# A change to a kernel

A Trainium2 kernel in Tile for eight cores. Each change is traced through the code before it is run; then its result is given, and at the end why.

## The inputs

From the reference program:

~~~python
kernel_name = 'mk_seq_preln_d2_jaxref_r8_2521b6'
~~~

The reference program's inputs, by name, type and shape, before any split over the cores:

~~~text
L0_attn_x: bfloat16 [2, 1024, 128]
L0_attn_w_qkv: bfloat16 [384, 128]
L0_attn_w_proj: bfloat16 [128, 128]
L0_attn_b_proj: bfloat16 [128]
L0_attn_w_dwc: bfloat16 [128, 3]
L0_attn_b_dwc: bfloat16 [128]
L0_ffn_router_w: bfloat16 [8, 128]
L0_ffn_w1: bfloat16 [8, 128, 512]
L0_ffn_w2: bfloat16 [8, 512, 128]
L1_attn_Wa: bfloat16 [128, 128]
L1_attn_Wx: bfloat16 [128, 128]
L1_attn_ba: bfloat16 [128]
L1_attn_bx: bfloat16 [128]
L1_attn_Lam: bfloat16 [128]
L1_ffn_router_scale: bfloat16 [128]
L1_ffn_router_w: bfloat16 [128, 8]
L1_ffn_gating_w: bfloat16 [8, 2, 256, 128]
L1_ffn_linear_w: bfloat16 [8, 256, 128]
L1_ffn_per_expert_scale: bfloat16 [8]
~~~

## The kernel

This version passes the check below.

~~~python
import math
from contextlib import ExitStack
from concourse import bass, mybir
fp32 = mybir.dt.float32
bf16 = mybir.dt.bfloat16
f16 = mybir.dt.float16
f32r = mybir.dt.float32r
A = mybir.AluOpType
F = mybir.ActivationFunctionType
X = mybir.AxisListType.X
ET = mybir.EngineType
LN8 = math.log(8.0)
EPS = 1e-6
def input_shard_spec():
    return {"L0_attn_x": ("core_a", ("core_b", "hbm"), None)}
def kernel(tc, ins, outs):
    nc = tc.nc
    pe, act, dve, pool = nc.tensor, nc.scalar, nc.vector, nc.gpsimd
    groups = [list(range(8))]
    P = 128
    with (
        tc.sbuf_pool(name="const", bufs=1) as cp,
        tc.sbuf_pool(name="work", bufs=1) as wp,
        tc.sbuf_pool(name="rot", bufs=4) as rp,
        tc.psum_pool(name="psum", bufs=1) as pp,
        tc.manual_schedule(engines={ET.PE, ET.Activation, ET.DVE, ET.Pool, ET.SP}),
    ):
        def ps(name, tag="m", dt=fp32, cols=512):
            return pp.tile([P, cols], dt, name=name, tag=tag, bufs={"m": 2, "h": 4, "y": 2}[tag])
        x = cp.tile([P, 2, P], bf16, name="x")
        nc.sync.dma_start(out=x[:], in_=ins["L0_attn_x"][0, :, :].rearrange("(j p) c -> p j c", j=2))
        wqkv = cp.tile([P, 3, P], bf16, name="wqkv")
        nc.scalar.dma_start(out=wqkv[:], in_=ins["L0_attn_w_qkv"][:, :].rearrange("(k o) c -> o k c", o=P))
        junk = cp.tile([P, 512], bf16, name="junk")
        dve.memset(junk[:], 0.5)
        dum = wp.tile([P, 1], fp32, name="dum")
        act.activation(dum[:], junk[:, 0:1], F.Exp)
        pid = nc.vector.partition_id()
        sts = cp.tile([P, 8, 9], fp32, name="sts")
        dve.memset(sts[:], 0.0)
        dve.memset(sts[:, :, 8:9], 1e-5 * P)
        cols = cp.tile([P, 4], bf16, name="cols")
        gat = cp.tile([P, 8, 2, 2, P], bf16, name="gat")
        w1 = cp.tile([P, 8, 512], bf16, name="w1")
        w2 = cp.tile([P, 8, 4, P], bf16, name="w2")
        lin = cp.tile([P, 8, 2, P], bf16, name="lin")
        wproj = cp.tile([P, P], bf16, name="wproj")
        nc.scalar.dma_start(out=wproj[:], in_=ins["L0_attn_w_proj"][:, :])
        rw0 = cp.tile([8, P], bf16, name="rw0")
        nc.sync.dma_start(out=rw0[:], in_=ins["L0_ffn_router_w"][:, :])
        wdwc = cp.tile([P, 3], bf16, name="wdwc")
        nc.sync.dma_start(out=wdwc[:], in_=ins["L0_attn_w_dwc"][:, :])
        bdwc = cp.tile([P, 1], bf16, name="bdwc")
        nc.scalar.dma_start(out=bdwc[:], in_=ins["L0_attn_b_dwc"][:].unsqueeze(1))
        bproj = cp.tile([1, P], bf16, name="bproj")
        nc.scalar.dma_start(out=bproj[:], in_=ins["L0_attn_b_proj"][:].unsqueeze(0))
        nc.scalar.dma_start(out=cols[:, 2:3], in_=ins["L1_attn_Lam"][:].unsqueeze(1))
        for e in (0, 4):
            nc.sync.dma_start(
                out=gat[:, e : e + 4], in_=ins["L1_ffn_gating_w"][e : e + 4, :, :, :].rearrange("e j (h k) d -> h e j k d", k=2)
            )
        def w1_load(e):
            nc.sync.dma_start(out=w1[:, e : e + 2], in_=ins["L0_ffn_w1"][e : e + 2, :, :].rearrange("e c h -> c e h"))
        def w2_load(e):
            nc.sync.dma_start(
                out=w2[:, e : e + 2], in_=ins["L0_ffn_w2"][e : e + 2, :, :].rearrange("e (p k) c -> p e k c", k=4)
            )
        w1_load(0)
        w2_load(0)
        wa = cp.tile([P, 2, P], bf16, name="wa")
        rw1 = cp.tile([P, 8], bf16, name="rw1")
        pes = cp.tile([P, 8], bf16, name="pes")
        idf = cp.tile([P, P], fp32, name="idf")
        pool.memset(idf[:], 0.0)
        pool.affine_select(
            out=idf[:], in_=idf[:], compare_op=A.not_equal, fill=1.0, base=0, pattern=[[-1, P]], channel_multiplier=1
        )
        idb = cp.tile([P, P], bf16, name="idb")
        dve.tensor_copy(idb[:], idf[:])
        nhalf = cp.tile([P, 2], fp32, name="nhalf")
        pool.memset(nhalf[:], -0.5)
        pidp = nc.gpsimd.partition_id()
        class LN:
            def __init__(self, name, src, i0, xn=None, pt=None, xT=None):
                self.mv = wp.tile([P, 2, 2], fp32, name="mv" + name)
                self.rs = wp.tile([P, 2], fp32, name="rs" + name)
                self.src, self.i0, self.xn, self.pt, self.xT = src, i0, xn, pt, xT
            def bn(self, j):
                dve.bn_stats(sts[:, self.i0 + j, :6], self.src[j])
            def ag(self, j):
                dve.bn_aggr(self.mv[:, j], sts[:, self.i0 + j])
                pool.tensor_tensor(self.rs[:, j : j + 1], self.mv[:, j, 1:2], nhalf[:, 0:1], A.pow)
            def nrm(self, j):
                dve.tensor_scalar(
                    self.xn[:, j], self.src[j], self.mv[:, j, 0:1], self.rs[:, j : j + 1], A.subtract, A.mult
                )
            def ap(self, j):
                self.nrm(j)
                self.tp(j)
            def tp(self, j):
                pe.transpose(self.pt[j][:, :P], self.xn[:, j], idf[:])
            def co(self, j):
                dve.tensor_copy(self.xT[:, j * P : (j + 1) * P], self.pt[j][:, :P])
        def top2(lg, j, name, tscale):
            mx = wp.tile([P, 8], fp32, name=f"mx{name}{j}")
            dve.max(mx[:], lg)
            d = wp.tile([P, 1], fp32, name=f"d{name}{j}")
            dve.tensor_tensor(d[:], mx[:, 0:1], mx[:, 1:2], A.subtract)
            th = wp.tile([P, 1], fp32, name=f"th{name}{j}")
            act.activation(th[:], d[:], F.Tanh, scale=tscale)
            g2 = wp.tile([P, 8], fp32, name=f"g2{name}{j}")
            dve.tensor_scalar(g2[:], lg, mx[:, 1:2], 0.5, A.is_ge, A.mult)
            sg = wp.tile([P, 8], fp32, name=f"sg{name}{j}")
            dve.tensor_scalar(sg[:], lg, mx[:, 0:1], 0.5, A.is_ge, A.subtract)
            if name == "s":
                dve.tensor_tensor(g2[:], g2[:], pes[:], A.mult)
            dve.scalar_tensor_tensor(sg[:], sg[:], 2.0, g2[:], A.mult, A.mult)
            def fin():
                cm = wp.tile([P, 8], fp32, name=f"cm{name}{j}")
                dve.scalar_tensor_tensor(cm[:], sg[:], th[:], g2[:], A.mult, A.add)
                return cm
            return fin
        def warm(t, n, c=512):
            for _ in range(n):
                pe.matmul(t[:, :c], junk[:, :P], junk[:, :c], start=True, stop=True, skip_group_check=True)
        lam = cp.tile([P, 1], fp32, name="lam")
        pt_ = [ps("pt") for _ in range(2)]
        warm(pt_[1], 7)
        pw = ps("pw", "y", dt=bf16, cols=1024)
        for k in range(3):
            pe.transpose(pw[:, k * P : (k + 1) * P], wqkv[:, k], idb[:])
        xn1 = wp.tile([P, 2, P], fp32, name="xn1")
        xnT = wp.tile([P, 2, P], f32r, name="xnT")
        ln1 = LN("a", [x[:, 0], x[:, 1]], 0, xn1, pt_, xnT[:].rearrange("p j t -> p (j t)"))
        for j in range(2):
            ln1.bn(j)
            ln1.ag(j)
        v1 = wp.tile([P, 2, 129], f32r, name="v1")
        pool.tensor_scalar(v1[:, :, 128:129], idf[:, 0:2].unsqueeze(2), 0.0, 1.0, A.mult, A.add)
        epsc = cp.tile([P, 1], fp32, name="epsc")
        pool.memset(epsc[:], EPS)
        mask = cp.tile([P, 16, 8], fp32, name="mask")
        pool.memset(mask[:], 0.0)
        pool.affine_select(
            out=mask[:], in_=mask[:], compare_op=A.is_gt, fill=1.0, base=-7, pattern=[[-8, 16], [0, 8]], channel_multiplier=1
        )
        pool.affine_select(
            out=mask[:], in_=mask[:], compare_op=A.is_ge, fill=0.0, base=0, pattern=[[-8, 16], [0, 8]], channel_multiplier=1
        )
        A1 = cp.tile([P, 10, 11], fp32, name="A1")
        pool.memset(A1[:], 0.0)
        coll = ExitStack()
        cc = coll.enter_context(tc.collective(replica_groups=groups, shared_outs=[A1[:]], sems=1))
        maskeps = cp.tile([P, P], fp32, name="maskeps")
        pool.tensor_scalar(maskeps[:], mask[:].rearrange("p a b -> p (a b)"), EPS, None, A.mult)
        zero = cp.tile([P, 256], fp32, name="zero")
        pool.memset(zero[:], 0.0)
        onesb = cp.tile([1, P], bf16, name="onesb")
        pool.memset(onesb[:], 1.0)
        onesf = cp.tile([1, P], f32r, name="onesf")
        pool.tensor_copy(onesf[:], onesb[:])
        tinyb = cp.tile([1, 258], bf16, name="tinyb")
        pool.memset(tinyb[:], 1e-30)
        ztab = cp.tile([P, 9], fp32, name="ztab")
        pool.memset(ztab[:], 1.0)
        pool.memset(ztab[:, 0:9:4], 0.0)
        A2 = cp.tile([P, 8, 2], fp32, name="A2")
        cs = cp.tile([P, 9], fp32, name="cs")
        pool.memset(cs[:], 0.0)
        every_ = [cp.tile([64, 8, 2 * P], bf16, name=f"every{j}") for j in range(2)]
        wT = cp.tile([P, 384], f32r, name="wT")
        act.copy(wT[:], pw[:, :384])
        for j in range(2):
            ln1.ap(j)
        for j in range(2):
            ln1.co(j)
        pkk = [ps("pkk", "h") for _ in range(2)]
        pvv = ps("pvv", "h")
        pq = ps("pq", "h")
        for j in range(2):
            pe.matmul(pkk[j][:, :P], xnT[:, j], wT[:, 128:256], start=True, stop=True)
        for j in range(2):
            pe.matmul(pvv[:, j * P : (j + 1) * P], xnT[:, j], wT[:, 256:384], start=True, stop=True)
        pe.matmul(pq[:, :256], wT[:, 0:128], xnT[:].rearrange("p j t -> p (j t)"), start=True, stop=True)
        pw2 = ps("pw2", "y", dt=bf16, cols=1024)
        pe.transpose(pw2[:, :128], wproj[:], idb[:])
        pe.transpose(pw2[:, 128:136], rw0[:], idb[:8, :8])
        wT2 = cp.tile([P, 136], f32r, name="wT2")
        k1 = wp.tile([P, 2, P], fp32, name="k1")
        k2 = wp.tile([P, 2, P], fp32, name="k2")
        k3 = wp.tile([P, 32, 8], fp32, name="k3")
        ksr = wp.tile([P, 32], fp32, name="ksr")
        kh = wp.tile([P, 32, 8], f32r, name="kh")
        hs2 = [slice(0, 16), slice(16, 32)]
        for j in range(2):
            dve.tensor_scalar(k1[:, j], pkk[j][:, :P], 0.0, EPS, A.max, A.add)
        for j in range(2):
            act.activation(k2[:, j], k1[:, j], F.Square)
        act.copy(v1[:, :, :128], pvv[:, :256].rearrange("p (j c) -> p j c", j=2))
        for j in range(2):
            dve.tensor_tensor(k3[:, hs2[j]].rearrange("p h d -> p (h d)"), k2[:, j], k1[:, j], A.mult)
        for j in range(2):
            dve.tensor_reduce(ksr[:, hs2[j]], k3[:, hs2[j]], X, A.add)
        for j in range(2):
            dve.reciprocal(ksr[:, hs2[j]], ksr[:, hs2[j]])
        for j in range(2):
            dve.tensor_tensor(kh[:, hs2[j]], k3[:, hs2[j]], ksr[:, hs2[j]].unsqueeze(2).broadcast_to([P, 16, 8]), A.mult)
        q1 = wp.tile([P, 256], fp32, name="q1")
        act.activation(q1[:], pq[:, :256], F.Relu)
        q2 = wp.tile([P, 256], fp32, name="q2")
        act.activation(q2[:], q1[:], F.Square, bias=epsc[:])
        q3 = wp.tile([P, 258], f32r, name="q3")
        pay1 = wp.tile([P, 11], fp32, name="pay1")
        dve.scalar_tensor_tensor(q3[:, 1:257], q1[:], EPS, q2[:], A.add, A.mult)
        dve.tensor_copy(pay1[:, 9:11], q3[:, 1:257:255])
        idr = cp.tile([P, P], f32r, name="idr")
        pool.tensor_copy(idr[:], idf[:])
        dw = cp.tile([P, 3], fp32, name="dw")
        pool.tensor_copy(dw[:], wdwc[:])
        pool.tensor_scalar(dw[:, 1:2], dw[:, 1:2], 1.0, None, A.add)
        bdr = cp.tile([P, 1], f32r, name="bdr")
        pool.tensor_copy(bdr[:], bdwc[:])
        gT = cp.tile([P, 8, 2, 2, P], bf16, name="gT")
        def gat_t(e):
            pg = ps("pg", "h", dt=bf16, cols=1024)
            for i in range(8):
                pe.transpose(pg[:, i * P : (i + 1) * P], gat[:, e + i // 4, (i // 2) % 2, i % 2], idb[:])
            act.copy(gT[:, e : e + 2].rearrange("p e j k h -> p (e j k h)"), pg[:])
        pk_ = ps("pk", "y")
        gat_t(0)
        gat_t(2)
        warm(pk_, 2)
        pk = pk_
        khv = kh[:].rearrange("p (j h) d -> p j (h d)", j=2)
        for j in range(2):
            pe.matmul(pk[:, :129], khv[:, j], v1[:, j], start=(j == 0), stop=(j == 1))
        gat_t(4)
        px_ = [ps("px") for _ in range(2)]
        warm(px_[1], 2)
        km = wp.tile([P, 16, 8], fp32, name="km")
        dve.tensor_tensor(km[:], pk[:, :128].rearrange("p (h e) -> p h e", e=8), mask[:], A.mult)
        dve.tensor_copy(pay1[:, 8:9], pk[:, 128:129])
        dve.tensor_reduce(pay1[:, 0:8], km[:].rearrange("p h e -> p e h"), X, A.add)
        inc = cc.remote_dma_broadcast_einops(A1[:, 1:9, :], pay1[:], remote_sem=cc.sems[0], repeat="R p f -> S p R f")
        cc.wait_inc(cc.sems[0], inc, acquire=[A1[:]])
        coll.close()
        dve.memset(w1[0:1, 2, 0:1], 0.0)
        dve.tensor_copy(wT2[:], pw2[:, :136])
        w1_load(2)
        w2_load(2)
        w1_load(4)
        w2_load(4)
        w1_load(6)
        w2_load(6)
        nc.sync.dma_start(out=wa[:, 0], in_=ins["L1_attn_Wa"][:, :])
        nc.sync.dma_start(out=wa[:, 1], in_=ins["L1_attn_Wx"][:, :])
        for i, k in ((0, "L1_attn_ba"), (1, "L1_attn_bx"), (3, "L1_ffn_router_scale")):
            nc.sync.dma_start(out=cols[:, i : i + 1], in_=ins[k][:].unsqueeze(1))
        nc.sync.dma_start(out=rw1[:], in_=ins["L1_ffn_router_w"][:, :])
        nc.sync.dma_start(out=pes[:], in_=ins["L1_ffn_per_expert_scale"][:].unsqueeze(0).broadcast_to([P, 8]))
        for e in (0, 4):
            nc.sync.dma_start(
                out=lin[:, e : e + 4], in_=ins["L1_ffn_linear_w"][e : e + 4, :, :].rearrange("e (h k) d -> h e k d", k=2)
            )
        wpj = cp.tile([P, 3, P], f32r, name="wpj")
        for s in range(3):
            dve.tensor_scalar(wpj[:, s], wT2[:, :128].bitcast(fp32), dw[:, s : s + 1], None, A.mult)
        rw0h = cp.tile([P, 8], bf16, name="rw0h")
        pool.tensor_copy(rw0h[:], wT2[:, 128:136].bitcast(fp32))
        pb = ps("pb", "y")
        pe.matmul(pb[:1, :P], bdr[:], wT2[:, :128], start=True, stop=False)
        pe.matmul(pb[:1, :P], onesb[:, :1], bproj[:], start=False, stop=True)
        brow = cp.tile([1, P], f32r, name="brow")
        act.copy(brow[:], pb[:1, :P])
        gat_t(6)
        pool.tensor_scalar(lam[:], cols[:, 2:3], -40.0, None, A.max)
        act.activation(lam[:], lam[:], F.Exp, scale=-1.0)
        act.activation(lam[:], lam[:], F.Ln, bias=1.0)
        act.activation(dum[:], epsc[:], F.Gelu)
        pd = ps("pd", "h")
        pn = ps("pn", "h")
        pe.matmul(pd[:, :258], onesb[:], tinyb[:], start=True, stop=False, skip_group_check=True)
        kvs = wp.tile([P, 9], fp32, name="kvs")
        g4 = (pid // 4) * 4
        dve.tensor_reduce(kvs[:], A1[:, bass.ds(g4 + 1, 4), 0:9].rearrange("p s f -> p f s"), X, A.add)
        ksd = wp.tile([P, 16], f32r, name="ksd")
        dve.scalar_tensor_tensor(
            ksd[:], mask[:, :, 0], kvs[:, 8:9], maskeps[:].rearrange("p (a b) -> p a b", b=8)[:, :, 0], A.mult, A.add
        )
        pr = ps("pr", "h")
        pde = ps("pde", "h")
        rd = wp.tile([P, 2, 16], fp32, name="rd")
        rdx = wp.tile([P, 2, 16, 8], f32r, name="rdx")
        for j in range(2):
            pe.matmul(pde[:, 16 * j : 16 * j + 16], q3[:, 1 + j * P : 1 + (j + 1) * P], ksd[:], start=True, stop=True)
        kvw = wp.tile([P, 16, 8], f32r, name="kvw")
        ksw = wp.tile([P, P], f32r, name="ksw")
        pool.tensor_tensor(q3[:, 0:1], A1[:, bass.ds(pidp, 1), 10], ztab[:, bass.ds(pidp, 1)], A.mult)
        pool.tensor_tensor(q3[:, 257:258], A1[:, bass.ds(pidp + 2, 1), 9], ztab[:, bass.ds(pidp + 1, 1)], A.mult)
        dve.tensor_tensor(kvw[:], mask[:], kvs[:, 0:8].unsqueeze(1).broadcast_to([P, 16, 8]), A.mult)
        pe.matmul(pn[:, :258], kvw[:].rearrange("p h e -> p (h e)"), q3[:], start=True, stop=True)
        def rcp(j):
            dve.reciprocal(rd[:, j], pde[:, 16 * j : 16 * j + 16])
            (dve, pool)[j].tensor_copy(rdx[:, j], rd[:, j].unsqueeze(2).broadcast_to([P, 16, 8]))
            pe.matmul(
                pr[:, j * P : (j + 1) * P], rdx[:, j].rearrange("p h e -> p (h e)"), idr[:], start=True, stop=True
            )
        rcp(0)
        dve.scalar_tensor_tensor(ksw[:], mask[:].rearrange("p a b -> p (a b)"), kvs[:, 8:9], maskeps[:], A.mult, A.add)
        pe.matmul(pd[:, :258], ksw[:], q3[:], start=False, stop=True, skip_group_check=True)
        rcp(1)
        for j in range(2):
            pe.matmul(px_[j][:, :P], idb[:], x[:, j], start=True, stop=False, skip_group_check=True)
            pe.matmul(px_[j][:, :P], onesf[:], brow[:], start=False, stop=False, skip_group_check=True)
        pt2_ = [ps("pt2", "y") for _ in range(2)]
        warm(pt2_[1], 7, 128)
        rden = wp.tile([P, 258], fp32, name="rden")
        rex = wp.tile([P, 256], fp32, name="rex")
        oT = wp.tile([P, 258], f32r, name="oT")
        act.copy(rex[:, :P], pr[:, :P])
        act.copy(rex[:, P:], pr[:, P:256])
        edges = (slice(0, 130, 129), slice(257, 258))
        def norm_den(j):
            dve.reciprocal(rden[:, edges[j]], pd[:, edges[j]])
            dve.tensor_tensor(oT[:, edges[j]], pn[:, edges[j]], rden[:, edges[j]], A.mult)
        def conv(j, a, b):
            dve.tensor_tensor(oT[:, a:b], pn[:, a:b], rex[:, a - 1 : b - 1], A.mult)
            for k in range(3):
                pe.matmul(
                    px_[j][:, :P], oT[:, j * P + k : j * P + k + P], wpj[:, k], start=False, stop=(k == 2), skip_group_check=True
                )
        xn2 = wp.tile([P, 2, P], fp32, name="xn2")
        xT2 = wp.tile([P, 256], f16, name="xT2")
        ln2 = LN("b", [px_[j][:, :P] for j in range(2)], 2, xn2, pt2_, xT2)
        norm_den(0)
        norm_den(1)
        conv(0, 1, 129)
        warm(pt2_[1], 7, 128)
        ln2.bn(0)
        ln2.ag(0)
        conv(1, 130, 257)
        ln2.ap(0)
        acc = wp.tile([P, 2, P], fp32, name="acc")
        xT2l = wp.tile([P, 256], f16, name="xT2l")
        units = [(j, e) for j in range(2) for e in range(8)]
        hs_, py_, cm0, plg_ = {}, {}, {}, {}
        w1v = w1[:].rearrange("p e (h k) -> p e k h", k=4)
        def mm1(u):
            j, e = units[u]
            ph = ps("ph", "h")
            for k in range(4):
                pe.matmul(ph[:, k * P : (k + 1) * P], w1v[:, e, k], xT2[:, j * P : (j + 1) * P], start=True, stop=True)
            hs = rp.tile([P, 512], f16, name="hs")
            act.activation(hs[:], ph[:], F.Gelu)
            hs_[u] = hs
        def mm2(u):
            j, e = units[u]
            py_[u] = ps("py", "h" if u > 13 else "y" if u % 2 else "m")
            for k in range(4):
                pe.matmul(py_[u][:, :P], hs_[u][:, k * P : (k + 1) * P], w2[:, e, k], start=(k == 0), stop=(k == 3))
        def comb0(u):
            j, e = units[u]
            dve.scalar_tensor_tensor(acc[:, j], py_[u][:, :P], cm0[j][:, e : e + 1], acc[:, j], A.mult, A.add)
        def logits0(j):
            c = slice(j * P, (j + 1) * P)
            plg_[j] = ps("plg", "h" if j == 0 else "m")
            pe.matmul(plg_[j][:, :8], xT2[:, c], rw0h[:], start=True, stop=False)
            pe.matmul(plg_[j][:, :8], xT2l[:, c], rw0h[:], start=False, stop=True)
        act.copy(acc[:, 0], px_[0][:, :P])
        ln2.co(0)
        mm1(0)
        dve.tensor_tensor(xT2l[:, :P], pt2_[0][:, :P], xT2[:, :P], A.subtract)
        ln2.bn(1)
        ln2.ag(1)
        mm1(1)
        logits0(0)
        fin = top2(plg_[0][:, 0:8], 0, "r", 0.5)
        mm1(2)
        mm2(0)
        ln2.nrm(1)
        cm0[0] = fin()
        cc = coll.enter_context(tc.collective(replica_groups=groups, shared_outs=[A2[:]], sems=1))
        abias = cp.tile([P, 1], fp32, name="abias")
        pool.tensor_scalar(abias[:], lam[:], -1.0, -0.5 * LN8, A.mult, A.add)
        hb = cp.tile([P, 2], fp32, name="hb")
        pool.tensor_scalar(hb[:], cols[:, 0:2], 0.5, None, A.mult)
        rw1s = cp.tile([P, 8], fp32, name="rw1s")
        rw1h = cp.tile([P, 8], f16, name="rw1h")
        rw1l = cp.tile([P, 8], f16, name="rw1l")
        rsc = cp.tile([P, 1], fp32, name="rsc")
        pool.tensor_copy(rsc[:], cols[:, 3:4])
        pool.tensor_scalar(rw1s[:], rw1[:], rsc[:], None, A.mult)
        pool.tensor_copy(rw1h[:], rw1s[:])
        pool.tensor_tensor(rw1l[:], rw1s[:], rw1h[:], A.subtract)
        hpes = cp.tile([P, 8], fp32, name="hpes")
        pool.tensor_scalar(hpes[:], pes[:], 0.5, None, A.mult)
        war = cp.tile([P, 2, P], f32r, name="war")
        pool.tensor_copy(war[:], wa[:])
        xn3 = wp.tile([P, 2, P], fp32, name="xn3")
        pt3_ = {}
        xT3 = wp.tile([P, 256], f32r, name="xT3")
        ln3 = LN("c", [acc[:, 0], acc[:, 1]], 4, xn3, pt3_, xT3)
        for u in range(3, 16):
            mm1(u)
            mm2(u - 2)
            if u == 3:
                ln2.tp(1)
            comb0(u - 3)
            if u == 3:
                ln2.co(1)
                act.copy(acc[:, 1], px_[1][:, :P])
            if u == 4:
                dve.tensor_tensor(xT2l[:, P:], pt2_[1][:, :P], xT2[:, P:], A.subtract)
            if u == 6:
                logits0(1)
            if u == 7:
                fins = [None, top2(plg_[1][:, 0:8], 1, "r", 0.5)]
            if u == 9:
                cm0[1] = fins[1]()
            if u == 10:
                ln3.bn(0)
                ln3.ag(0)
            if u == 12:
                ln3.nrm(0)
        pt3_[0] = ps("pt3")
        pe.transpose(pt3_[0][:, :P], xn3[:, 0], idf[:])
        mm2(14)
        comb0(13)
        mm2(15)
        tr = wp.tile([P, 256], fp32, name="tr")
        at = wp.tile([P, 256], fp32, name="at")
        ti = wp.tile([P, 256], fp32, name="ti")
        sq = wp.tile([P, 256], fp32, name="sq")
        gx = wp.tile([P, 256], fp32, name="gx")
        PY = wp.tile([P, 2, 256], fp32, name="PY")
        px3_ = {}
        pz_ = {}
        def gates(j):
            c = slice(j * P, (j + 1) * P)
            pz_[j] = [ps("pz", "h") for _ in range(2)]
            for s in range(2):
                pe.matmul(pz_[j][s][:, :P], war[:, s], xT3[:, c], start=True, stop=True)
            act.activation(tr[:, c], pz_[j][0][:, :P], F.Tanh, scale=0.5, bias=hb[:, 0:1])
            act.activation(ti[:, c], pz_[j][1][:, :P], F.Tanh, scale=0.5, bias=hb[:, 1:2])
            act.activation(at[:, c], tr[:, c], F.Exp, scale=-0.5 * LN8, bias=abias[:])
        def decay(j):
            c = slice(j * P, (j + 1) * P)
            dve.scalar_tensor_tensor(sq[:, c], at[:, c], -1.0, at[:, c], A.mult, A.mult)
            dve.tensor_scalar(sq[:, c], sq[:, c], -1.0, None, A.max)
        def scanp(j):
            c = slice(j * P, (j + 1) * P)
            init = 1.0 if j == 0 else PY[:, 0, 127:128]
            dve.tensor_tensor_scan(PY[:, 0, c], at[:, c], zero[:, :P], init, A.mult, A.add)
        def gxs(j):
            c = slice(j * P, (j + 1) * P)
            dve.scalar_tensor_tensor(gx[:, c], ti[:, c], 1.0, pt3_[j][:, :P], A.add, A.mult)
        dve.tensor_copy(xT3[:, :P], pt3_[0][:, :P])
        gates(0)
        comb0(14)
        comb0(15)
        ln3.bn(1)
        ln3.ag(1)
        ln3.nrm(1)
        pt3_[1] = ps("pt3")
        for j in range(2):
            px3_[j] = ps("px3", "y")
        warm(px3_[0], 7)
        pe.transpose(pt3_[1][:, :P], xn3[:, 1], idf[:])
        dve.tensor_copy(xT3[:, P:], pt3_[1][:, :P])
        decay(0)
        gates(1)
        warm(px3_[0], 8)
        for j in range(2):
            pe.matmul(px3_[j][:, :P], idf[:], acc[:, j], start=True, stop=False, skip_group_check=True)
        gxs(0)
        scanp(0)
        decay(1)
        gxs(1)
        scanp(1)
        bt = wp.tile([P, 256], fp32, name="bt")
        for j in range(2):
            c = slice(j * P, (j + 1) * P)
            act.activation(sq[:, c], sq[:, c], F.Sqrt, bias=1.0)
            dve.scalar_tensor_tensor(bt[:, c], sq[:, c], 0.5, gx[:, c], A.mult, A.mult)
        dve.tensor_tensor_scan(PY[:, 1], at[:], bt[:], 0.0, A.mult, A.add)
        pay2 = wp.tile([P, 2], fp32, name="pay2")
        dve.tensor_tensor(pay2[:], PY[:, :, 255], ztab[:, bass.ds(pid + 1, 1)].broadcast_to([P, 2]), A.mult)
        act.activation(dum[:], epsc[:], F.Gelu_apprx_tanh)
        pt4_ = [ps("pt4") for _ in range(2)]
        warm(pt4_[1], 2)
        inc = cc.remote_dma_broadcast_einops(A2[:], pay2[:], remote_sem=cc.sems[0], repeat="R p f -> S p R f")
        cc.wait_inc(cc.sems[0], inc, acquire=[A2[:]])
        coll.close()
        for j in range(2):
            pe.matmul(
                px3_[j][:, :P], PY[:, 1, j * P : (j + 1) * P], idf[:], start=False, stop=False, skip_group_check=True
            )
        dve.tensor_tensor_scan(cs[:, 1:9], A2[:, :, 0], A2[:, :, 1], 0.0, A.mult, A.add)
        warm(pt4_[1], 4)
        dg = wp.tile([P, P], fp32, name="dg")
        dve.tensor_scalar(dg[:], idf[:], cs[:, bass.ds(pid, 1)], None, A.mult)
        for j in range(2):
            pe.matmul(px3_[j][:, :P], PY[:, 0, j * P : (j + 1) * P], dg[:], start=False, stop=True, skip_group_check=True)
        warm(pt4_[1], 5)
        xn4 = wp.tile([P, 2, P], fp32, name="xn4")
        xT4 = wp.tile([P, 256], f16, name="xT4")
        xT4l = wp.tile([P, 256], f16, name="xT4l")
        xs = wp.tile([P, 2, 8, P], bf16, name="xs")
        cmb = wp.tile([P, 2, 8], bf16, name="cmb")
        bcs = wp.tile([P, 8, P], bf16, name="bcs")
        g_, ac_, cm1, plg_ = {}, {}, {}, {}
        units = [(j, e) for j in range(2) for e in range(0, 8, 2)]
        hb_ = [ps(f"hb{i}", "h") for i in range(4)]
        def gmm0(u, g0, now=True):
            j, e = units[u]
            s = slice(j * P, (j + 1) * P)
            for i in range(4):
                pe.matmul(g0[:, i * P : (i + 1) * P], gT[:, e + i // 2, 0, i % 2], xT4[:, s], start=True, stop=True)
            g_[u] = wp.tile([P, 512], bf16 if u >= 6 else fp32, name=f"ge{u}")
            if now:
                gelu(u, g0)
        def gelu(u, g0):
            act.activation(g_[u][:], g0[:], F.Gelu_apprx_tanh)
        def gmm1(u, g1, gated=True):
            j, e = units[u]
            for i in range(4):
                r = xs[:, j, e + i // 2] if gated else xT4[:, j * P : (j + 1) * P]
                pe.matmul(g1[:, i * P : (i + 1) * P], gT[:, e + i // 2, 1, i % 2], r, start=True, stop=True)
            g_[u] = (g_[u], g1)
        def gmul(u):
            ge, g1 = g_[u]
            ac = rp.tile([P, 512], bf16, name="ac")
            dve.tensor_tensor(ac[:], ge[:], g1[:], A.mult)
            ac_[u] = ac
        def g1_copy(u, a, b):
            ge, g1 = g_[u]
            gc = wp.tile([P, b - a], bf16, name=f"gc{u}_{a}")
            act.copy(gc[:], g1[:, a:b])
            return gc
        def gmul_part(u, a, b, src):
            ac = wp.tile([P, b - a], bf16, name=f"acp{u}_{a}")
            dve.tensor_tensor(ac[:], g_[u][0][:, a:b], src, A.mult)
            for i in range(a // P, b // P):
                ac_[u, i] = ac[:, i * P - a : (i + 1) * P - a]
        def lmm(u, ks=range(4), last=False):
            j, e = units[u]
            for i in ks:
                pe.matmul(
                    px3_[j][:, :P],
                    ac_[u, i] if (u, i) in ac_ else ac_[u][:, i * P : (i + 1) * P],
                    lin[:, e + i // 2, i % 2],
                    start=False,
                    stop=(last and i == ks[-1]),
                    skip_group_check=True,
                )
        def lmm_raw(u, py):
            j, e = units[u]
            for i in range(2):
                o = py[:, i * P : (i + 1) * P]
                for k in range(2):
                    pe.matmul(o, ac_[u][:, (2 * i + k) * P : (2 * i + k + 1) * P], lin[:, e + i, k], start=(k == 0), stop=(k == 1))
        def scale_raw(u, py):
            j, e = units[u]
            ys = rp.tile([P, 256], bf16, name="ys")
            for i in range(2):
                c = slice(i * P, (i + 1) * P)
                act.activation(ys[:, c], py[:, c], F.Copy, scale=cm1[j][:, e + i : e + i + 1])
            return ys
        def add_raw(j, ys):
            for i in range(2):
                pe.matmul(
                    px3_[j][:, :P], idb[:], ys[:, i * P : (i + 1) * P], start=False, stop=False, skip_group_check=True
                )
        def spread(j, e, bc):
            for i in range(4):
                pe.matmul(
                    bc[:, i * P : (i + 1) * P],
                    cmb[:, j, e + i : e + i + 1].broadcast_to([P, P]),
                    idb[:],
                    start=True,
                    stop=True,
                )
        ob = [wp.tile([P, P], bf16, name=f"ob{j}") for j in range(2)]
        def send(j, cc):
            inc = cc.remote_dma_broadcast_einops(
                every_[j][:].rearrange("p r (t f) -> p r t f", t=2),
                ob[j][:].rearrange_multi_partition("(p t) f -> p t f", t=2),
                remote_sem=cc.sems[j],
                repeat="R p t f -> S p R t f",
            )
            cc.wait_inc(cc.sems[j], inc, acquire=[every_[j][:]])
            nc.sync.dma_start(
                out=outs[0][:, :, :].rearrange("b (r j p t) c -> p j (b r) (t c)", r=4, j=2, t=2)[:, j], in_=every_[j][:]
            )
        with tc.collective(replica_groups=groups, shared_outs=[every_[0][:], every_[1][:]], sems=2) as cc:
            def logits1(j):
                c = slice(j * P, (j + 1) * P)
                dve.tensor_tensor(xT4l[:, c], pt4_[j][:, :P], xT4[:, c], A.subtract)
                plg_[j] = hb_[2][:, 8 * j : 8 * j + 8]
                o = plg_[j][:, :8]
                pe.matmul(o, xT4[:, c], rw1h[:], start=True, stop=False)
                pe.matmul(o, xT4l[:, c], rw1h[:], start=False, stop=False)
                pe.matmul(o, xT4[:, c], rw1l[:], start=False, stop=True)
            ln4 = LN("d", [px3_[j][:, :P] for j in range(2)], 6, xn4, pt4_, xT4)
            vv = wp.tile([P, 2], fp32, name="vv")
            mvv = wp.tile([P, 2, 2], fp32, name="mvv")
            mx = wp.tile([P, 2, 8], fp32, name="mx4")
            dd = wp.tile([P, 2], fp32, name="dd4")
            th = wp.tile([P, 2], fp32, name="th4")
            g2 = wp.tile([P, 2, 8], fp32, name="g24")
            sg = wp.tile([P, 2, 8], fp32, name="sg4")
            def sel(j):
                lg = plg_[j][:, 0:8]
                dve.scalar_tensor_tensor(g2[:, j], lg, mx[:, j, 1:2], hpes[:], A.is_ge, A.mult)
                dve.tensor_scalar(sg[:, j], lg, mx[:, j, 0:1], 0.5, A.is_ge, A.subtract)
            def cmul(j, dst):
                dve.scalar_tensor_tensor(dst, sg[:, j], th[:, j : j + 1], g2[:, j], A.mult, A.add)
            def gated(j, e, n, bc):
                dve.tensor_tensor(
                    xs[:, j, e : e + n],
                    bc[:, : n * P].rearrange("p (e t) -> p e t", e=n),
                    xT4[:, j * P : (j + 1) * P].unsqueeze(1).broadcast_to([P, n, P]),
                    A.mult,
                )
            ln4.bn(0)
            ln4.ag(0)
            ln4.bn(1)
            ln4.ag(1)
            for j in range(2):
                dve.bn_aggr(mvv[:, j], sts[:, 6 + j, :6])
            ln4.ap(0)
            warm(pt4_[1], 1)
            ln4.co(0)
            pool.tensor_tensor(vv[:], mvv[:, :, 1], ln4.rs[:], A.mult)
            pool.tensor_tensor(vv[:], vv[:], ln4.rs[:], A.mult)
            pool.tensor_scalar(vv[:], vv[:], EPS, 512.0, A.add, A.mult)
            pool.tensor_tensor(vv[:], vv[:], nhalf[:], A.pow)
            h0, h1, h2, h3 = hb_
            m0, m1 = pt4_
            def gate1(eng, i):
                eng.tensor_tensor(
                    xs[:, 1, i : i + 2], bcs[:, i : i + 2], xT4[:, P:].unsqueeze(1).broadcast_to([P, 2, P]), A.mult
                )
            def evac(e, bc):
                for i in (0, 2) if e == 0 else (6, 4):
                    act.copy(bcs[:, i : i + 2].rearrange("p e t -> p (e t)"), bc[:, (i - e) * P : (i - e + 2) * P])
                    if i < 6:
                        gate1(pool, i)
            gmm0(0, h0)
            ln4.ap(1)
            logits1(0)
            gmm0(1, m0)
            ln4.co(1)
            gmm1(0, h1, False)
            dve.max(mx[:, 0], plg_[0][:, 0:8])
            gmm0(2, h0, now=False)
            gmm1(1, h3, False)
            logits1(1)
            dve.tensor_tensor(dd[:, 0:1], mx[:, 0, 0:1], mx[:, 0, 1:2], A.subtract)
            act.activation(th[:, 0:1], dd[:, 0:1], F.Tanh, scale=vv[:, 0:1])
            gelu(2, h0)
            gmul(0)
            gmm0(3, m1)
            gmm0(4, m0, now=False)
            lmm_raw(0, h1)
            sel(0)
            dve.max(mx[:, 1], plg_[1][:, 0:8])
            dve.scalar_tensor_tensor(sg[:, 0], sg[:, 0], 2.0, g2[:, 0], A.mult, A.mult)
            dve.tensor_tensor(dd[:, 1:2], mx[:, 1, 0:1], mx[:, 1, 1:2], A.subtract)
            act.activation(th[:, 1:2], dd[:, 1:2], F.Tanh, scale=vv[:, 1:2])
            gelu(4, m0)
            cmul(0, cmb[:, 0])
            cm1[0] = wp.tile([P, 8], fp32, name="cm4")
            pool.tensor_copy(cm1[0][:], cmb[:, 0])
            ys0 = scale_raw(0, h1)
            gmm0(5, m1, now=False)
            spread(0, 4, h0)
            sel(1)
            dve.scalar_tensor_tensor(sg[:, 1], sg[:, 1], 2.0, g2[:, 1], A.mult, A.mult)
            cmul(1, cmb[:, 1])
            gated(0, 4, 4, h0)
            gelu(5, m1)
            gmm0(6, m0, now=False)
            spread(1, 0, h2)
            add_raw(0, ys0)
            evac(0, h2)
            gelu(6, m0)
            gmm1(2, h1)
            gmul(1)
            gmm1(3, h0)
            spread(1, 4, h3)
            evac(4, h3)
            gmul(2)
            lmm_raw(1, h2)
            ys1 = scale_raw(1, h2)
            gmul(3)
            gate1(dve, 6)
            gmm0(7, m1)
            gmm1(4, h1)
            gmm1(5, m0)
            gmul(4)
            gmul(5)
            gmm1(7, h0)
            gc7 = g1_copy(7, 0, 512)
            lmm(2)
            gmm1(6, h3)
            gc6 = [g1_copy(6, 0, 256), g1_copy(6, 256, 512)]
            add_raw(0, ys1)
            lmm(3, last=True)
            act.copy(ob[0][:], px3_[0][:, :P])
            send(0, cc)
            lmm(4)
            lmm(5)
            gmul_part(7, 0, 512, gc7[:])
            gmul_part(6, 0, 256, gc6[0][:])
            gmul_part(6, 256, 512, gc6[1][:])
            lmm(7)
            lmm(6, [0, 1])
            lmm(6, [2, 3], last=True)
            act.copy(ob[1][:], px3_[1][:, :P])
            send(1, cc)
~~~

## The check

Each version is built for the chip and then run in the instruction-level simulator with its race detector on. The run must end, and the outputs must be finite and agree with the reference within bounds. A version can fail by a data race, a semaphore race, a deadlock, NaN or inf, wrong values, a read of memory that it has not written, or a refusal by the build. The simulator fills memory that was never written with NaN and refuses most reads of bytes that still belong to an earlier tile. Tile gives a tile its slot at its first write; tiles of one tag take their slots in the order in which the code first writes them, while other ready work may be reordered; a deadlock over slots is found when the kernel is built.

## Change 1, to the kernel above

~~~diff
--- before.py
+++ after.py
@@ -287,6 +287,7 @@
         dve.scalar_tensor_tensor(
             ksd[:], mask[:, :, 0], kvs[:, 8:9], maskeps[:].rearrange("p (a b) -> p a b", b=8)[:, :, 0], A.mult, A.add
         )
+        pt2_ = [ps("pt2", "y") for _ in range(2)]
         pr = ps("pr", "h")
         pde = ps("pde", "h")
         rd = wp.tile([P, 2, 16], fp32, name="rd")
@@ -305,26 +306,24 @@
             pe.matmul(
                 pr[:, j * P : (j + 1) * P], rdx[:, j].rearrange("p h e -> p (h e)"), idr[:], start=True, stop=True
             )
+        for j in range(2):
+            pe.matmul(px_[j][:, :P], idb[:], x[:, j], start=True, stop=False, skip_group_check=True)
+            pe.matmul(px_[j][:, :P], onesf[:], brow[:], start=False, stop=False, skip_group_check=True)
+        warm(pt2_[1], 3, 128)
         rcp(0)
+        warm(pt2_[1], 1, 128)
         dve.scalar_tensor_tensor(ksw[:], mask[:].rearrange("p a b -> p (a b)"), kvs[:, 8:9], maskeps[:], A.mult, A.add)
         pe.matmul(pd[:, :258], ksw[:], q3[:], start=False, stop=True, skip_group_check=True)
+        warm(pt2_[1], 4, 128)
         rcp(1)
-        for j in range(2):
-            pe.matmul(px_[j][:, :P], idb[:], x[:, j], start=True, stop=False, skip_group_check=True)
-            pe.matmul(px_[j][:, :P], onesf[:], brow[:], start=False, stop=False, skip_group_check=True)
-        pt2_ = [ps("pt2", "y") for _ in range(2)]
-        warm(pt2_[1], 7, 128)
         rden = wp.tile([P, 258], fp32, name="rden")
-        rex = wp.tile([P, 256], fp32, name="rex")
         oT = wp.tile([P, 258], f32r, name="oT")
-        act.copy(rex[:, :P], pr[:, :P])
-        act.copy(rex[:, P:], pr[:, P:256])
         edges = (slice(0, 130, 129), slice(257, 258))
         def norm_den(j):
             dve.reciprocal(rden[:, edges[j]], pd[:, edges[j]])
             dve.tensor_tensor(oT[:, edges[j]], pn[:, edges[j]], rden[:, edges[j]], A.mult)
         def conv(j, a, b):
-            dve.tensor_tensor(oT[:, a:b], pn[:, a:b], rex[:, a - 1 : b - 1], A.mult)
+            dve.tensor_tensor(oT[:, a:b], pn[:, a:b], pr[:, a - 1 : b - 1], A.mult)
             for k in range(3):
                 pe.matmul(
                     px_[j][:, :P], oT[:, j * P + k : j * P + k + P], wpj[:, k], start=False, stop=(k == 2), skip_group_check=True
@@ -335,7 +334,7 @@
         norm_den(0)
         norm_den(1)
         conv(0, 1, 129)
-        warm(pt2_[1], 7, 128)
+        warm(pt2_[1], 12, 128)
         ln2.bn(0)
         ln2.ag(0)
         conv(1, 130, 257)
~~~

### Trace

1. The hunks.
   - Hunk 1 moves the creation of `pt2_` (tag "y", 2 slots) ahead of `pr` and `pde`.
   - Hunk 2a moves the four seed matmuls into `px_[0..1]` (tag "m") ahead of `rcp(0)`.
   - Hunk 2b replaces one `warm(pt2_[1], 7, 128)` with 3, 1 and 4 fillers around `rcp(0)` and the `ksw` matmul.
   - Hunk 2c deletes `rex` and its two `act.copy` calls from `pr`.
   - Hunk 2d makes `conv` read `pr[:, a - 1 : b - 1]` as its second input.
   - Hunk 3 raises the fillers after `conv(0, 1, 129)` from 7 to 12.

2. Slots of tag "y". Does the earlier `pt2_` take a slot too soon? First writes run `pw`, `pw2`, `pk`, `pb`, `pt2_[1]` (fillers), `pt2_[0]` (the transpose in `ln2.ap(0)`). `pt2_[1]` takes the slot of `pw2`, whose last reader is the `wT2` copy, and the first matmul into `pb` already waits for that copy. `pt2_[0]` needs the slot of `pb`, read by `act.copy(brow[:], pb[:1, :P])`. The tile() call takes no slot, and the write order is unchanged. No cycle.

3. Seed matmuls. Who writes `brow`, `onesf`, `idb` and `x` before them? `brow` comes from the ScalarE copy of `pb`, which precedes `gat_t(6)`; the other three are set far earlier. `px_[1]` took its fillers before the first collective's broadcast, and `start=True` restarts its group. `px_[0]` is first written here, in the other "m" slot, released once `ln1.co` has read the `pt_` tiles. The conv matmuls with `start=False` still follow. This closes.

4. Fillers. `pd` has an open group: `start=True` with `tinyb`, later `start=False` with `ksw`. Could a filler with `start=True` clear its bits? The Trainium skill's PSUM page says the clear covers the output's own 2 KiB bank in the written quadrants. `pt2_[1]` and `pd` are separate live tiles in separate banks, so `pd` keeps its bits. The 12 later fillers also write only `pt2_[1]`, before `ln2.tp(1)` writes it with data. Harmless.

5. PE and DVE order around `rcp`. PE runs seeds, 3 fillers, the `pr` half 0 matmul (waits on `rdx[:, 0]`), 1 filler, the `pd` matmul (waits on `ksw`), 4 fillers, then the `pr` half 1 matmul (waits on pool's `rdx[:, 1]`). DVE produces reciprocal 0, its copy, `ksw`, reciprocal 1. None of these waits on a later PE instruction. No deadlock.

6. Life of `pr`. Its release moves from the second `rex` copy to `conv(1, 130, 257)`. The first writes of tag "h" run `pd`, `pde`, `pn`, `pr`, then `ph` of `mm1(0)`, `ph` of `mm1(1)`, `plg`, `ph` of `mm1(2)`. The conv product reading `pr` comes on DVE ahead of `ln2.co(0)`, and the `ph` matmuls come after that. The wait is satisfiable.

7. Indices. `conv(0, 1, 129)` reads `pr[:, 0:128]`; `conv(1, 130, 257)` reads `pr[:, 129:256]`. `rcp(0)` writes columns 0–127 and `rcp(1)` writes 128–255. Every column read is written, and Tile orders the same-bank DVE read after the PE writes. Column 129 of `oT`, from `pn` column 129, is handled by the edge slice. No NaN, no race.

8. Operand legality of the new read: `dve.tensor_tensor(oT[:, a:b], pn[:, a:b], pr[:, a - 1 : b - 1], A.mult)`. Where do the inputs live? `pn = ps("pn", "h")` and `pr = ps("pr", "h")` both come from `pp`, the PSUM pool. The deleted `rex` was a `wp` tile in SBUF, so the old instruction had one PSUM input. The skill's PSUM page states that a VectorE instruction may take at most one tensor input from PSUM; given two, trn2 reads the second as zeros and reports no error. Neither exempt case applies: `pr` is a 127- or 128-column tensor, not a pointer scalar, and this is no match pair. Both `conv` calls break the rule. `norm_den` does not, since `rden` is SBUF.

9. The form of the failure. If a check of operands stands in the build, it stops here before any value exists. If it does not, the second input reads as zero, so the interior columns of `oT` become 0, the conv matmuls add almost nothing to `px_`, and layer 0's attention output is lost: finite and wrong. The printed lines do not show whether that check exists.

10. Weighing. Slots, bits, order and coverage close in steps 2 to 7. The one fault is the double PSUM input of `conv`, present on every schedule. A refusal of the illegal operand would be met first and is the likelier forecast; wrong values come second.

Verdict before the run: the build refuses it (chance of passing: 10 in 100).

### Result

The version was refused by the build.

~~~text
AssertionError: tensor_tensor: in0 and in1 cannot both be in PSUM; an instruction reads at most one non-scalar input from PSUM (copy one to SBUF first)
~~~

## Trying a fix

Step 8 found this fault. The message's in0 is `pn[:, a:b]` and its in1 is `pr[:, a - 1 : b - 1]`, both tag "h" tiles of `pp`. One must reach SBUF first; `pn` is chosen because it is ready before `pr`, so `conv` still reads `pr` directly and the `rex` copies stay deleted.

~~~diff
--- before.py
+++ after.py
@@ -301,4 +301,6 @@
         dve.tensor_tensor(kvw[:], mask[:], kvs[:, 0:8].unsqueeze(1).broadcast_to([P, 16, 8]), A.mult)
         pe.matmul(pn[:, :258], kvw[:].rearrange("p h e -> p (h e)"), q3[:], start=True, stop=True)
+        pns = wp.tile([P, 256], fp32, name="pns")
+        act.copy(pns[:], pn[:, 1:257])
         def rcp(j):
             dve.reciprocal(rd[:, j], pde[:, 16 * j : 16 * j + 16])
@@ -324,5 +326,5 @@
             dve.tensor_tensor(oT[:, edges[j]], pn[:, edges[j]], rden[:, edges[j]], A.mult)
         def conv(j, a, b):
-            dve.tensor_tensor(oT[:, a:b], pn[:, a:b], pr[:, a - 1 : b - 1], A.mult)
+            dve.tensor_tensor(oT[:, a:b], pns[:, a - 1 : b - 1], pr[:, a - 1 : b - 1], A.mult)
             for k in range(3):
                 pe.matmul(
~~~

`conv` now has one PSUM input, and `pns` column c holds `pn` column c + 1, so the products are those of the passing kernel. The copy waits only for the `pn` matmul, and `pns` has the size of the deleted `rex`. `norm_den` still pairs `pn` with SBUF `rden`. What remains is a fault hidden behind the refusal, in the moved seeds, the fillers or the longer life of `pr`; steps 2 to 7 close those, so a pass is likely. Chance of passing: 90 in 100.

The patched version was refused by the build.

~~~text
(Matmult: I-290)Source Kernel "test_kernel:timed_kernel"File "kernel.py",line 236 [INTERNAL_ERROR] [NCC_IXCG864] ISA check failed - Please open a support ticket at https:/issues/new. You may also be able to obtain more information using the 'XLA_IR_DEBUG' and 'XLA_HLO_DEBUG' environment variables.
~~~

### A second try, on top of the first

The first fault is gone: the two-PSUM-input assertion no longer shows, and a later check, which it had stopped the build before, now refuses a `Matmult`. Counted back from the hunk header, where 287 is the `ksd` instruction's first line, line 236 is `pe.matmul(pk[:, :129], khv[:, j], v1[:, j], ...)`, ahead of every changed line. The message names no rule. What stands out is the f32r moving operand `v1[:, j]`: 129 elements, an odd count, and for j = 1 a start 129 × 4 = 516 bytes into `v1`, off an 8-byte boundary. The other printed f32r moving operands have even counts and even element starts, such as `q3` with 258. An odd count or start is thus the likely cause. Width 130 makes both even; the spare column needs defined values, so it gets ones too, and nothing reads `pk` column 129.

~~~diff
--- before.py
+++ after.py
@@ -136,6 +136,8 @@
             ln1.bn(j)
             ln1.ag(j)
-        v1 = wp.tile([P, 2, 129], f32r, name="v1")
-        pool.tensor_scalar(v1[:, :, 128:129], idf[:, 0:2].unsqueeze(2), 0.0, 1.0, A.mult, A.add)
+        v1 = wp.tile([P, 2, 130], f32r, name="v1")
+        pool.tensor_scalar(
+            v1[:, :, 128:130], idf[:, 0:4].rearrange("p (j c) -> p j c", j=2), 0.0, 1.0, A.mult, A.add
+        )
         epsc = cp.tile([P, 1], fp32, name="epsc")
         pool.memset(epsc[:], EPS)
@@ -234,5 +236,5 @@
         khv = kh[:].rearrange("p (j h) d -> p j (h d)", j=2)
         for j in range(2):
-            pe.matmul(pk[:, :129], khv[:, j], v1[:, j], start=(j == 0), stop=(j == 1))
+            pe.matmul(pk[:, :130], khv[:, j], v1[:, j], start=(j == 0), stop=(j == 1))
         gat_t(4)
         px_ = [ps("px") for _ in range(2)]
~~~

Both `pk` matmuls now stream 130 written columns from even starts, and columns 0 to 128 of `pk` keep their values, so the payload is unchanged. The data of `v1` grow by 8 bytes per partition. The main doubt is the rule itself: the message gives none, and the same line stands in the kernel that passed, so something else may decide the refusal. A further refused matmul could also follow. The patch is harmless to the values, but a pass is only somewhat likely. Chance of passing: 62 in 100.

The patched version passed the check.

The pass confirms that one PSUM input per `conv` product satisfies the build, and that widening `v1` and the slice of `pk` that the matmul writes ends the second refusal; no chip ran the patched version. It cures the first fault at the price of one `act.copy` of `pn`. The second cause stays a guess: "An odd count or start is thus the likely cause" meets a passing kernel with the same 129-column matmul, and no run separates count from start.

## Why change 1 failed

The deciding rule stands on the skill's PSUM page and in the build's assertion: a VectorE instruction may take at most one tensor input from PSUM. In the passing kernel `rex`, an SBUF tile filled by `act.copy` from `pr`, kept both `conv` calls within it. The build refuses the failing version, so no program exists and nothing reaches a chip.

For the second refusal no rule is established. The matmul blamed for it is also in the passing kernel, so its odd width and its odd start for j = 1 do not alone explain why the first try was refused. The runs show only that the same program with width 130 is accepted.

The trace in hindsight. The forecast was right and step 8 decided it; the column counts of 127 and 128 recount correctly.

Step 9 left open whether the build checks operands and step 10 guessed that it does; the assertion settles that such a check exists. The finite wrong values that step 9 gave as the alternative were not run, since the build stopped first.

The closures in steps 2 to 7 on slots, filler banks, engine order and coverage were not tested by the first result. The patched version keeps the moved seeds and fillers and the longer life of `pr`, and its pass bears them out for that arrangement. The trace named no second fault, and the refusal after the first try was foreseen by no step; why it arose there and not in the passing kernel stays open.

To carry over. When a change deletes a copy out of PSUM and lets a VectorE instruction read the PSUM tile directly, check which memory its other tensor input, if it has one, lives in: at most one may be in PSUM, and a pointer scalar does not count.
